# Transformer decoder layer: self-attention, quantised cross-attention, routed experts

A Trainium2 kernel in raw Bass, and a series of changes to it. Each change is traced through the code, then its result is given.

The kernel runs a decoder layer over 16 batches, two to a tile of 128 rows, with one instruction stream per engine and counting semaphores between them. While batch b goes through the eight head pairs of cross-attention, twelve units project the context of batch b + 1 through the single PSUM bank `BANK_KV`: in each of three chunks, two key units and two value units. The tensor engine fills the bank and raises `unit_done`. The scalar and vector engines empty it into `k_two` or `v_sb` and raise `unit_out`, which releases the next unit and the sync engine's key transfers. Self-attention steps of the next tile and projection steps of the previous tile are placed between these by slot tables, and the expert stage follows after the last batch.

## The inputs

The reference program's inputs, by name, type and shape:

~~~text
x: float32 [16, 56, 256]
ctx_2048: float32 [16, 1500, 256]
L0_attn_w_qkv: float32 [768, 256]
L0_attn_w_out: float32 [256, 256]
L0_attn_w_c1: float32 [64, 256]
L0_attn_w_c2: float32 [1, 64]
L0_xattn_wq: float32 [256, 256]
L0_xattn_bq: float32 [256]
L0_xattn_wkv: float32 [512, 256]
L0_xattn_bkv: float32 [512]
L0_xattn_wp: float32 [256, 256]
L0_xattn_bp: float32 [256]
L0_ffn_gate_w: float32 [256, 8]
L0_ffn_gate_b: float32 [8]
L0_ffn_w1: float32 [8, 256, 1024]
L0_ffn_b1: float32 [8, 1024]
L0_ffn_w2: float32 [8, 1024, 256]
L0_ffn_b2: float32 [8, 256]
~~~

## The kernel

This version passes the check below. Parts that the changes do not touch are left out, as marked.

~~~python
from contextlib import ExitStack
import numpy as np
import concourse.bass as bass
from concourse import mybir
ALU = mybir.AluOpType
ACT = mybir.ActivationFunctionType
AX = mybir.AxisListType
F32 = mybir.dt.float32
F32R = mybir.dt.float32r
BF16 = mybir.dt.bfloat16
F16 = mybir.dt.float16
U32 = mybir.dt.uint32
I32 = mybir.dt.int32
B, S, D = 16, 56, 256
M = 1500
H, DH = 16, 16
E, F = 8, 1024
P = 128
CH = D // P
SP = 64
TILES = B * SP // P
HG = P // DH
PD = 2 * DH
KS = 3 * PD
KA = KS + 2
PAIRS = H // 2
QW = 2 * S
VW = DH + 1
CHUNKS, MC = 3, 500
MT = 125
TPC = MC // MT
UNITS = 4 * CHUNKS
FT = F // P
EARLY_W1, EARLY_W2 = 6, 3
A_STEPS = 15
GT = 2 * B * S // P + E - 1
DUMP = GT * P
EPS = 1e-5
ROUND = 12582912.0
SHIFT = 4096.0
MASKED = -1e30
BANK_S = 0
BANK_T = 3
BANK_O = 5
BANK_KV = 6
XG_BANK, Y_BANK = 0, 1
H_BANK, TH_BANK = 2, 4
BANK_A = 7
def decoder_layer(nc, x_tok, x_T, ctx_T, w_qkv_T, w_out_T, wq, bq_row, w_kv_T, bk_col, bv_row, wp, bp_row,
                  gate_w, gate_b_row, w1, b1, w2, b2, rope_cos, rope_sin, head_mask, pair_mask, causal, ident, iota_row, sel,
                  before, valid, dump, iota_tiles, out):
    with ExitStack() as ctx:
        def sb(name, shape, dt=F32):
            return ctx.enter_context(nc.sbuf_tensor(name, shape, dt))[:]
        def sem(name):
            return ctx.enter_context(nc.semaphore(name))
        ps = ctx.enter_context(nc.psum_tensor("ps", [P, 8, 512], F32))
# ... lines 58 to 87 left out
        def sb(name, shape, dt=F32):
            return attention.enter_context(nc.sbuf_tensor(name, shape, dt))[:]
# ... lines 90 to 204 left out
        k_hi_done = sem("k_hi_done")
        unit_out = sem("unit_out")
        s_done = sem("s_done")
        max_done = sem("max_done")
# ... lines 209 to 290 left out
        m1_done = sem("m1_done")
        hb_done = sem("hb_done")
        gelu_done = sem("gelu_done")
        th_done = sem("th_done")
        hT_act = sem("hT_act")
        hT_dve = sem("hT_dve")
        m2_done = sem("m2_done")
        y_ready = sem("y_ready")
        gathered = [sem(f"gathered{t}") for t in range(TILES)]
        f_sum = sem("f_sum")
        f_stat = sem("f_stat")
        f_var = sem("f_var")
        f_rstd = sem("f_rstd")
        f_out = sem("f_out")
        k_dram = nc.dram_tensor("k_dram", (CH, P, 2, MC), F16).ap()
        xs = nc.dram_tensor("xs", (DUMP + 2 * TILES * P, D), F32).ap()
        ys = nc.dram_tensor("ys", (GT * P, D), F32).ap()
        xs_tiles = xs[0:DUMP].rearrange("(g p) n -> g p n", p=P)
        ys_tiles = ys.rearrange("(g p) n -> g p n", p=P)
        FOR_KV = [(wkv_raw, w_kv_T), (bk_sb[:], bk_col), (bv_b[:], bv_row)]
        FOR_DEC = [(wqkv_sb[:], w_qkv_T), (cos_sb[:], rope_cos), (sin_sb[:], rope_sin), (id32[:], ident),
                   (hmask[:], head_mask), (pmask[:], pair_mask), (causal_sb[:], causal), (wout_sb[:], w_out_T)]
        SMALL = [(w_nat[0], wq), (w_nat[1], wp), (bq_b[:], bq_row), (bp_b[:], bp_row), (gw_sb[:], gate_w),
                 (gb_b[:], gate_b_row), (sel_sb[:], sel), (before32, before), (valid_sb[:], valid),
                 (dump_sb[:], dump), (iota_t[:], iota_tiles), (iota8[:], iota_row)]
        def unit_slots(slot):
            edges = [0, 2, 3, 5, 6, 8, 9, 11, UNITS]
            us = list(range(edges[slot - 1], edges[slot]))
            return us[:1], us[1:]
        B_SLOTS = {3: 0, 5: 1, 6: 2, 9: 3, 10: 4, 11: 5}
        A_AT = {s: s - 1 if s < 6 else s - 2 for s in range(1, 2 + A_STEPS) if s != 6}
        A_AT_ACT = {s: k for s, k in A_AT.items() if k not in (4, 9)} | {6: 4, 12: 9}
        block = ctx.enter_context(nc.Block())
        at = {}
        @block.vector
        def _(dve):
            V = nc.vector
            def quantise(src, am, s, rs, t1, dst, own, n, rows):
                shape = [P, rows, D]
                V.tensor_reduce(am, src, AX.X, ALU.max, apply_absolute_value=True).then_inc(own, 1)
                dve.wait_ge(own, n + 1)
                V.tensor_scalar(s, am, 1.0 / 127.0, 1e-8, ALU.mult, ALU.max).then_inc(own, 1)
                dve.wait_ge(own, n + 2)
                V.reciprocal(rs, s).then_inc(own, 1)
                dve.wait_ge(own, n + 3)
                V.tensor_tensor(t1, src, rs.unsqueeze(2).to_broadcast(shape), ALU.mult).then_inc(own, 1)
                dve.wait_ge(own, n + 4)
                V.tensor_scalar(t1, t1, ROUND, ROUND - 127.0, ALU.add, ALU.max).then_inc(own, 1)
                dve.wait_ge(own, n + 5)
                V.tensor_scalar(dst, t1, ROUND + 127.0, ROUND, ALU.min, ALU.subtract).then_inc(own, 1)
            dve.wait_ge(kv_in, 16 * len(FOR_KV))
            V.tensor_copy(wkv_hi[:], wkv_raw).then_inc(set_dve, 1)
            dve.wait_ge(set_dve, 1)
            V.tensor_tensor(wkv_lo[:], wkv_raw, wkv_hi[:].bitcast(F32), ALU.subtract).then_inc(set_dve, 1)
            def weights_to_int8(n):
                quantise(w_nat[n], w_am[:, :, n], w_s[:, :, n], w_rs[:, :, n], w_t[n], w_int[n], set_dve, 2 + 8 * n, CH)
                for c in range(CH):
                    V.tensor_scalar(w_diag[n][:, c], id32[:], w_s[:, c, n:n + 1], None, ALU.mult).then_inc(set_dve, 1)
            def ctx_hi_step(b, j, c, first=False):
                k = (CHUNKS * j + c) % 2
                dve.wait_ge(ctx_in[k], 8 * (CHUNKS * b + c - k) + 16)
                if not first:
                    dve.wait_ge(unit_done, 4 * (CHUNKS * b + c - 1))
                V.tensor_copy(ctx_hi[:, k], ctx_raw[:, k]).then_inc(ctx_hi_done, 1)
            def unit_step(b, par, u):
                c, g = u // 4, u % 4
                if g < 2:
                    dve.wait_ge(unit_done, UNITS * b + u + 1)
                    dve.wait_ge(k_hi_done, 2 * (CHUNKS * b + c) + g + 1)
                    V.scalar_tensor_tensor(k_two[:, g, 1], ps[:, BANK_KV, 0:MC], bk_sb[:, g:g + 1], k_two[:, g, 0],
                                           ALU.add, ALU.subtract).then_inc(unit_out, 1)
            def max_step(b, p):
                n = PAIRS * b + p + 1
                dve.wait_ge(s_done, n)
                V.tensor_reduce(negmax[0:QW], ps[0:QW, BANK_S:BANK_S + CHUNKS, 0:MC], AX.XY, ALU.max,
                                negate=True).then_inc(max_done, 1)
                dve.wait_ge(max_done, n)
                V.tensor_scalar(nm_row[0:QW, KS:KS + 1], negmax[0:QW], 1.0 / SHIFT, None, ALU.mult).then_inc(nm_hi_done, 1)
                dve.wait_ge(nm_hi_done, n)
                V.scalar_tensor_tensor(nm_row[0:QW, KS + 1:KA], negmax[0:QW], 1.0 / SHIFT, nm_row[0:QW, KS:KS + 1],
                                       ALU.mult, ALU.subtract).then_inc(nm_lo_done, 1)
            def o_step(b, par, t):
                rows = slice(SP * par, SP * par + S)
                dve.wait_ge(o_back_done, b + 1)
                o = ps[rows, BANK_O, 0:H * VW].rearrange("p (h d) -> p h d", d=VW)
                V.reciprocal(rsum[rows].unsqueeze(2), o[:, :, DH:VW]).then_inc(rsum_done, 1)
                dve.wait_ge(rsum_done, b + 1)
                dst = o_all[rows, bass.ds(t, 1)].rearrange("p a (h d) -> p (a h) d", h=H)
                V.tensor_tensor(dst, o[:, :, 0:DH], rsum[rows].unsqueeze(2).to_broadcast([S, H, DH]), ALU.mult).then_inc(o_read, 1)
                dve.wait_ge(o_read, b + 1)
                flat = o_all[rows, bass.ds(t, 1)].rearrange("p a n -> p (a n)")
                V.tensor_tensor(flat, flat, bv_b[rows], ALU.add).then_inc(o_done, 1)
# ... lines 383 to 460 left out
            def kbd_part(j):
                dve.wait_ge(a_qkT_done, 1)
                for g in range(CH):
                    V.tensor_tensor(a_kbd[:, j, g], a_qkT[:, CH + g, SP * j:SP * j + SP].unsqueeze(1).to_broadcast([P, HG, SP]),
                                    hmask[:].unsqueeze(2).to_broadcast([P, HG, SP]), ALU.mult).then_inc(a_kbd_done, 1)
            def b_step(k, t):
                if k == 2:
                    dve.wait_ge(b_p_done, t + 1)
                    V.scalar_tensor_tensor(b_y, ps[:, BANK_A, 0:D], b_s[:], swp_b[:], ALU.mult, ALU.mult).then_inc(b_sum, 1)
                elif k == 5:
                    dve.wait_ge(b_gate_done, t + 1)
                    V.tensor_tensor(lg_all[:, bass.ds(t, 1)].rearrange("p a e -> p (a e)"), ps[:, BANK_A, 0:E], gb_b[:],
                                    ALU.add).then_inc(b_lg_done, 1)
                    dve.wait_ge(b_x2_kept, t + 1)
# ... lines 475 to 504 left out
            def unit_steps(b, j, us, ctx_on):
                for u in us:
                    unit_step(b, j, u)
                    if u % 4 == 3:
                        c = u // 4
                        if c == 0:
                            ctx_hi_step(b, j, 2)
                        elif ctx_on:
                            ctx_hi_step(b + 1, 1 - j, c - 1)
            def batch(b, j, t, t_next, units_on, t_before):
                ctx_on = t_next is not None
                for slot in range(1, PAIRS + 1):
                    early, late = unit_slots(slot) if units_on else ([], [])
                    if slot < PAIRS:
                        max_step(b, slot)
                    elif units_on:
                        max_step(b + 1, 0)
                    if slot == 2 and not (isinstance(b, int) and b == 0):
                        o_step(b - 1, 1 - j, t - 1 + j)
                    ak, bk = A_AT.get(PAIRS * j + slot, -1), B_SLOTS.get(PAIRS * j + slot, -1)
                    if ak == 0:
                        unit_steps(b + 1, 1 - j, early, ctx_on)
                    if t_next is not None:
                        a_step(ak, t_next)
                    if ak != 0:
                        unit_steps(b + 1, 1 - j, early, ctx_on)
                    if t_before is not None:
                        b_step(bk, t_before)
                        b_tail(bk, t_before)
                    unit_steps(b + 1, 1 - j, late, ctx_on)
            ctx_hi_step(0, 0, 0, True)
            dve.wait_ge(ctx_hi_done, 1)
            V.tensor_tensor(ctx_lo[:, 0], ctx_raw[:, 0], ctx_hi[:, 0].bitcast(F32), ALU.subtract).then_inc(ctx_lo_done, 1)
            ctx_hi_step(0, 0, 1, True)
            dve.wait_ge(dec_in, 16 * len(FOR_DEC))
            for k in range(A_STEPS):
                if k < UNITS:
                    unit_steps(0, 0, [k], True)
                a_step(k, 0)
                if k == 2:
                    kbd_part(0)
                elif k == 3:
                    dve.wait_ge(small_in, 16 * len(SMALL))
                    weights_to_int8(0)
                elif k == 5:
                    weights_to_int8(1)
                elif k == 7:
                    dve.wait_ge(set_dve, 18)
                    dve.wait_ge(set_act, 4)
                    dve.wait_ge(set_pool, 15)
                    V.tensor_scalar(swq_b[:], swq_b[:], DH ** -0.5, None, ALU.mult).then_inc(set_dve, 1)
                    V.tensor_scalar(bq_b[:], bq_b[:], DH ** -0.5, None, ALU.mult).then_inc(set_dve, 1)
                    dve.wait_ge(set_dve, 20)
            max_step(0, 0)
            batch(0, 0, 0, 1, True, None)
            batch(1, 1, 0, 1, True, None)
            with dve.Fori(1, TILES - 1) as it:
                batch(2 * it, 0, it, it + 1, True, it - 1)
                batch(2 * it + 1, 1, it, it + 1, True, it - 1)
            batch(B - 2, 0, TILES - 1, None, True, TILES - 2)
            batch(B - 1, 1, TILES - 1, None, False, TILES - 2)
            o_step(B - 1, 1, TILES - 1)
            for k in range(6):
                b_step(k, TILES - 1)
                b_tail(k, TILES - 1)
            n = [0]
            def own(ins):
                ins.then_inc(p_dve, 1)
                n[0] += 1
            def settle():
                dve.wait_ge(p_dve, n[0])
            dve.wait_ge(b_lg_done, TILES)
            lg, top, sel1, sel2, slots = lg_all, sm8[:, 1], sm8[:, 3], sm8[:, 4], sm8[:, 5]
            for t in range(TILES):
                own(V.max(top[:, t], lg[:, t]))
            settle()
            for t in range(TILES):
                own(V.max_index(idx8[:, t], top[:, t], lg[:, t]))
            own(V.tensor_tensor(sm[:, 7], top[:, :, 1], top[:, :, 0], ALU.subtract))
            at["gaps"] = n[0]
            settle()
            own(V.tensor_copy(sm8[:, 2], idx8[:]))
# ... lines 587 to 666 left out
            around(0, first=True)
            with dve.Fori(1, GT - 3) as g:
                around(g)
            for left in (3, 2, 1):
                around(GT - left, left)
            def normalise(t):
                dve.wait_ge(f_rstd, t + 1)
                V.tensor_scalar(o_all[:, t], acc[:, t], mv8[:, t, 0:1], sm[:, 5, t:t + 1],
                                ALU.subtract, ALU.mult).then_inc(f_out, 1)
# ... lines 676 to 679 left out
                    dve.wait_ge(f_sum, 2 * t + k + 1)
                V.bn_stats(st8[:, t], acc[:, t]).then_inc(f_stat, 1)
                dve.wait_ge(f_stat, 2 * t + 1)
                V.bn_aggr(mv8[:, t], st8[:, t]).then_inc(f_stat, 1)
                dve.wait_ge(f_stat, 2 * t + 2)
                V.tensor_scalar(sm[:, 4, t:t + 1], mv8[:, t, 1:2], EPS, None, ALU.add).then_inc(f_var, 1)
                if t >= 3:
                    normalise(t - 3)
            for t in range(TILES - 3, TILES):
                normalise(t)
        @block.sync
        def _(sp):
            for dst, src in FOR_KV:
                sp.dma_start(dst, src[:]).then_inc(kv_in, 16)
            def load_x(t, first=False):
                if not first:
                    sp.wait_ge(a_y_done, t)
                sp.dma_start(a_x[:], x_tok[bass.ds(t, 1)].rearrange("a p n -> (a p) n")).then_inc(x_in, 16)
                sp.dma_start(a_xT[:], x_T[bass.ds(t, 1)].rearrange("a p c n -> (a p) c n")).then_inc(x_in, 16)
            def load_ctx(b, j, c, first=False):
                if not first:
                    sp.wait_ge(ctx_lo_done, CHUNKS * b + c - 1)
                sp.dma_start(ctx_raw[:, (CHUNKS * j + c) % 2], ctx_T[bass.ds(b, 1), c].rearrange("a p c n -> (a p) c n")).then_inc(ctx_in[(CHUNKS * j + c) % 2], 16)
            def k_chunk(b, par, c, ctx_next):
                for g in range(CH):
                    sp.wait_ge(unit_out, UNITS * b + 4 * c + g + 1)
                    sp.dma_start(k_dram[g], k_two[:, g]).then_inc(k_out[g], 16)
                    sp.wait_ge(k_out[g], 16 * (CHUNKS * b + c + 1))
                    for i, part in enumerate((0, 1, 0)):
                        sp.dma_start(k_st[PD * i:PD * i + PD, par, 4 * g:4 * g + 4, MC * c:MC * c + MC],
                                     k_dram[g, :, part].rearrange("(r d) n -> d r n", r=4)).then_inc(k_in[g], 16)
                    if g == 0 and ctx_next is not None:
                        load_ctx(ctx_next[0], ctx_next[1], c)
            load_ctx(0, 0, 0, True)
            load_x(0, True)
            for dst, src in FOR_DEC:
                sp.dma_start(dst, src[:]).then_inc(dec_in, 16)
            load_ctx(0, 0, 1, True)
            for dst, src in SMALL:
                sp.dma_start(dst, src[:]).then_inc(small_in, 16)
            load_ctx(0, 0, 2)
            sp.wait_ge(set_pool, 11)
            sp.dma_start(k_st[KS:KA].rearrange("p a r n -> p (a r) n")[:, 1:, 0:M],
                         k_st[KS:KA, 0, 0:1, 0:M].to_broadcast([KA - KS, 2 * PAIRS - 1, M])).then_inc(ones_in, 16)
            k_chunk(0, 0, 0, (1, 1))
            sp.wait_ge(set_pool, 5)
            sp.dma_start(xs_tiles.rearrange("g p n -> p g n"), zeros[:].unsqueeze(1).to_broadcast([P, GT, D])).then_inc(zeroed, 16)
            k_chunk(0, 0, 1, (1, 1))
            k_chunk(0, 0, 2, (1, 1))
            with sp.Fori(0, TILES - 1) as it:
                load_x(it + 1)
                for j in range(2):
                    for c in range(CHUNKS):
                        k_chunk(2 * it + 1 + j, 1 - j, c, (2 * it + 2 + j, j))
            for c in range(CHUNKS):
                k_chunk(B - 1, 1, c, None)
# ... lines 736 to 742 left out
            def load_xg(g):
                sp.dma_start(xg[:], xs_tiles[bass.ds(g, 1)].rearrange("a p n -> (a p) n")).then_inc(xg_in, 16)
            def load_b1(g):
                e = sp.value_load(e_tab[0:1, bass.ds(g, 1)], min_val=0, max_val=E - 1)
                sp.dma_start(b1_row[:], b1[bass.ds(e, 1)].to_broadcast([P, F])).then_inc(b1_in, 16)
            def load_b2(g):
                e = sp.value_load(e_tab[0:1, bass.ds(g, 1)], min_val=0, max_val=E - 1)
                sp.dma_start(b2_row[:], b2[bass.ds(e, 1)].to_broadcast([P, D])).then_inc(b2_in, 16)
# ... lines 751 to 761 left out
            def around(g, left=GT):
# ... lines 763 to 770 left out
                if left > 1:
                    load_b2(g + 1)
            with sp.Fori(0, GT - 3) as g:
                around(g)
            for left in (3, 2, 1):
# ... lines 776 to 782 left out
        def _(pool):
# ... lines 784 to 797 left out
            def ctx_lo_step(b, j, c, first=False):
                if not first:
                    pool.wait_ge(unit_done, 4 * (CHUNKS * b + c - 1))
                k = (CHUNKS * j + c) % 2
                pool.wait_ge(ctx_hi_done, CHUNKS * b + c + 1)
                nc.gpsimd.tensor_tensor(ctx_lo[:, k], ctx_raw[:, k], ctx_hi[:, k].bitcast(F32),
                                        ALU.subtract).then_inc(ctx_lo_done, 1)
            def kbd_step(t, batches=(0, 1)):
                pool.wait_ge(a_qkT_done, t + 1)
                for g in range(CH):
                    for j in batches:
                        nc.gpsimd.tensor_tensor(
                            a_kbd[:, j, g],
                            a_qkT[:, CH + g, SP * j:SP * j + SP].unsqueeze(1).to_broadcast([P, HG, SP]),
                            hmask[:].unsqueeze(2).to_broadcast([P, HG, SP]), ALU.mult).then_inc(a_kbd_done, 1)
            def rstd_step(t):
                pool.wait_ge(a_ln, 3 * t + 3)
                nc.gpsimd.tensor_tensor(a_rstd[:], a_ve[:], neg_half[:, 0:1], ALU.pow).then_inc(a_rstd_done, 1)
            def b_rstd_step(t):
                pool.wait_ge(b_ln, 3 * t + 3)
                nc.gpsimd.tensor_tensor(b_rstd[:], b_ve[:], neg_half[:, 0:1], ALU.pow).then_inc(b_rstd_done, 1)
# ... lines 819 to 839 left out
            for j in range(2):
                for h in range(2):
                    qbd_step(0, j, h, True)
            def iteration(it, t_before):
                ctx_lo_step(2 * it + 1, 1, 1)
                kbd_step(it + 1)
                ctx_lo_step(2 * it + 1, 1, 2)
                ctx_lo_step(2 * it + 2, 0, 0)
                if t_before is not None:
                    b_rstd_step(t_before)
                ctx_lo_step(2 * it + 2, 0, 1)
                rstd_step(it + 1)
                ctx_lo_step(2 * it + 2, 0, 2)
                ctx_lo_step(2 * it + 3, 1, 0)
                for j in range(2):
                    for h in range(2):
                        qbd_step(it + 1, j, h)
            iteration(0, None)
            with pool.Fori(1, TILES - 1) as it:
                iteration(it, it - 1)
            ctx_lo_step(B - 1, 1, 1)
            ctx_lo_step(B - 1, 1, 2)
# ... lines 862 to 880 left out
                    pool.wait_ge(w_late[e], 16 * (2 - early))
                nc.gpsimd.memset(w_mark[:, e:e + 1], 0.0).then_inc(w_ready, 1)
            pool.wait_ge(y_out, 16 * GT)
            def last_rstd(t):
                pool.wait_ge(f_var, t + 1)
                nc.gpsimd.tensor_tensor(sm[:, 5, t:t + 1], sm[:, 4, t:t + 1], neg_half[:, 0:1], ALU.pow).then_inc(f_rstd, 1)
            for t in range(TILES):
                for k in range(2):
                    nc.gpsimd.indirect_dma_start(
                        out=got[:, k, t], out_offset=None, in_=ys,
                        in_offset=bass.IndirectOffsetOnAxis(ap=slot_gather[:, t, k:k + 1], axis=0)).then_inc(gathered[t], 16)
                if t >= 3:
                    last_rstd(t - 3)
            for t in range(TILES - 3, TILES):
                last_rstd(t)
        @block.scalar
        def _(act):
            def copy(dst, src):
                return nc.scalar.copy(dst, src)
            def weights_step(n):
                act.wait_ge(set_pe, 2 * n + 2)
                copy((wqqT, wpqT)[n][:], ps[:, BANK_S + n].bitcast(BF16)[:, 0:CH * D].rearrange("p (c n) -> p c n", c=CH)).then_inc(set_act, 1)
                act.wait_ge(set_pe, 2 * n + 3)
                copy((swq_b, swp_b)[n][:], ps[:, BANK_T + n, 0:D]).then_inc(set_act, 1)
            def k_hi_step(b, u):
                c, g = u // 4, u % 4
                if not (isinstance(b, int) and b == 0 and c == 0):
                    act.wait_ge(k_in[g], 48 * (CHUNKS * b + c))
                act.wait_ge(unit_done, UNITS * b + u + 1)
                nc.scalar.activation(k_two[:, g, 0], ps[:, BANK_KV, 0:MC], ACT.Identity,
                                     bias=bk_sb[:, g:g + 1]).then_inc(k_hi_done, 1)
            def v_step(b, par, u):
                c, g = u // 4, u % 4
                m = TPC * c + 2 * (g - 2)
                act.wait_ge(unit_done, UNITS * b + u + 1)
                copy(v_sb[0:MT, par, m:m + 2, :, 0:DH],
                     ps[0:MT, BANK_KV].rearrange("p (t h d) -> p t h d", t=2, h=H)).then_inc(unit_out, 1)
            def units(b_next, par, us):
                for u in us:
                    if u % 4 < 2:
                        k_hi_step(b_next, u)
                    else:
                        v_step(b_next, par, u)
            def row_step(b, par, p):
                act.wait_ge(row_done, PAIRS * b + p + 1)
                copy(qbd[KS:KA, par, p], ps[KS:KA, BANK_T:BANK_T + 2, TPC * QW:TPC * QW + S]).then_inc(row_out, 1)
            def exp_step(b, p, g):
                n = CHUNKS * p + g
                act.wait_ge(st_done, CHUNKS * PAIRS * b + n + 1)
                nc.scalar.activation(pT[0:MT, p % 2, TPC * g:TPC * g + TPC],
                                     ps[0:MT, BANK_T + n % 2, 0:TPC * QW].rearrange("p (t n) -> p t n", t=TPC),
                                     ACT.Exp).then_inc(exp_done, 1)
            def oT_step(b, half):
                act.wait_ge(pv_done, PAIRS * b + 4 * half + 4)
                copy(oT_sb[:, 4 * half:4 * half + 4], ps[:, BANK_O, 0:4 * QW].rearrange("p (c n) -> p c n", c=4)).then_inc(oT_done, 1)
            def a_step(k, t):
                if k == 1:
                    act.wait_ge(a_v_done, t + 1)
                    for j in range(2):
                        for hp in range(2):
                            src = ps[SP * j:SP * j + SP, BANK_A, 0:D].rearrange("p (r h d) -> p r h d", r=PAIRS, h=2)
                            copy(a_vb[SP * hp:SP * hp + SP, :, j, DH * hp:DH * hp + DH], src[:, :, hp]).then_inc(a_vb_done, 1)
                elif k == 2:
                    act.wait_ge(a_tqk_done, t + 1)
                    copy(a_qkT, ps[:, BANK_A].rearrange("p (c n) -> p c n", c=4)).then_inc(a_qkT_done, 1)
                elif k == 4:
                    act.wait_ge(a_sub_done, t + 1)
                    nc.scalar.activation(a_p, a_p, ACT.Exp).then_inc(a_exp_done, 1)
                elif k in (5, 6):
                    act.wait_ge(a_tp_done, 2 * t + k - 4)
                    copy(a_pT[:, 4 * (k - 5):4 * (k - 5) + 4], ps[:, BANK_A].rearrange("p (c n) -> p c n", c=4)).then_inc(a_pT_done, 1)
                elif k == 8:
                    act.wait_ge(a_to_done, t + 1)
                    copy(a_oT, ps[:, BANK_A, 0:D].rearrange("p (c n) -> p c n", c=CH)).then_inc(a_oT_done, 1)
                elif k == 9:
                    act.wait_ge(a_x1_done, t + 1)
                    copy(x1_all[:, bass.ds(t, 1)].rearrange("p a n -> p (a n)"), a_x1).then_inc(a_x1_kept, 1)
                elif k == 11:
                    act.wait_ge(a_txq_done, t + 1)
                    copy(a_xqT[:], ps[:, BANK_A].bitcast(BF16)[:, 0:D].rearrange("p (c n) -> p c n", c=CH)).then_inc(a_xqT_done, 1)
                elif k in (13, 14):
                    h = k - 13
                    act.wait_ge(a_tq_done, 2 * t + h + 1)
                    copy(q_st[:, 4 * h:4 * h + 4], ps[0:KS, BANK_A].rearrange("p (r n) -> p r n", r=4)).then_inc(a_qhi_done, 1)
            def b_step(k, t):
                if k == 1:
                    act.wait_ge(b_toq_done, t + 1)
                    copy(b_oqT, ps[:, BANK_A].bitcast(BF16)[:, 0:D].rearrange("p (c n) -> p c n", c=CH)).then_inc(b_oqT_done, 1)
                elif k == 4:
                    act.wait_ge(b_tx2_done, t + 1)
                    copy(b_x2T, ps[:, BANK_A, 0:D].rearrange("p (c n) -> p c n", c=CH)).then_inc(b_x2T_done, 1)
                    copy(acc[:, bass.ds(t, 1)].rearrange("p a n -> p (a n)"), b_x2).then_inc(b_x2_kept, 1)
            def batch(b, j, t_next, units_on, t_before):
                for slot in range(1, PAIRS + 1):
                    p = slot - 1
                    early, late = unit_slots(slot) if units_on else ([], [])
                    row_step(b, j, p)
                    exp_step(b, p, 0)
                    exp_step(b, p, 1)
                    if t_next is not None:
                        a_step(A_AT_ACT.get(PAIRS * j + slot, -1), t_next)
                    units(b + 1, 1 - j, early)
                    exp_step(b, p, 2)
                    if slot == 1 and not (isinstance(b, int) and b == 0):
                        oT_step(b - 1, 1)
                    elif slot == 5:
                        oT_step(b, 0)
                    if t_before is not None:
                        b_step(B_SLOTS.get(PAIRS * j + slot, -1), t_before)
                    units(b + 1, 1 - j, late)
            act.wait_ge(kv_in, 16 * len(FOR_KV))
            for k in range(A_STEPS):
                if k < UNITS:
                    units(0, 0, [k])
                a_step(k, 0)
                if k in (4, 6):
                    weights_step(k // 2 - 2)
            batch(0, 0, 1, True, None)
            batch(1, 1, 1, True, None)
            with act.Fori(1, TILES - 1) as it:
                batch(2 * it, 0, it + 1, True, it - 1)
                batch(2 * it + 1, 1, it + 1, True, it - 1)
            batch(B - 2, 0, None, True, TILES - 2)
            batch(B - 1, 1, None, False, TILES - 2)
            oT_step(B - 1, 1)
            for k in range(6):
                b_step(k, TILES - 1)
            act.wait_ge(p_dve, at["gaps"])
            nc.scalar.activation(sm[:, 8], sm[:, 7], ACT.Exp).then_inc(p_act, 1)
            def xgT_step(g):
                act.wait_ge(tx_done, g + 1)
                copy(xgT[:], ps[:, XG_BANK, 0:D].rearrange("p (c n) -> p c n", c=CH)).then_inc(xgT_done, 1)
            def gelu_step(g):
                act.wait_ge(hb_done, 2 * g + 2)
                nc.scalar.activation(hg[:], hb[:], ACT.Gelu_apprx_tanh).then_inc(gelu_done, 1)
            def around(g, left=GT):
                act.wait_ge(th_done, 2 * g + 1)
                copy(hT[:, 0:4], ps[:, TH_BANK].rearrange("p (f n) -> p f n", f=4)).then_inc(hT_act, 1)
                if left > 1:
                    gelu_step(g + 1)
                if left > 2:
                    xgT_step(g + 2)
            xgT_step(0)
            gelu_step(0)
            xgT_step(1)
            with act.Fori(0, GT - 3) as g:
                around(g)
            for left in (3, 2, 1):
                around(GT - left, left)
        @block.tensor
        def _(pe):
            mm = nc.tensor.matmul
            def transpose(dst, src, n):
                return nc.tensor.transpose(dst, src, (id16 if src.dtype == BF16 else id32)[0:n, 0:n])
            def weights_step(n):
                pe.wait_ge(set_pool, 14)
                pe.wait_ge(set_dve, 2 + 8 * n + 6)
                for g in range(CH):
                    for c in range(CH):
                        last = transpose(ps[:, BANK_S + n].bitcast(BF16)[:, c * D + g * P:c * D + g * P + P],
                                         w_int[n][:, g, c * P:c * P + P], P)
                last.then_inc(set_pe, 1)
                pe.wait_ge(set_dve, 2 + 8 * n + 8)
                mm(ps[:, BANK_T + n, 0:D], ones[:], w_diag[n].rearrange("p c n -> p (c n)"), start=True, stop=True).then_inc(set_pe, 1)
            SPLIT = ((0, 0), (0, 1), (1, 0))
            def unit(b, j, u, first=False):
                c, g = u // 4, u % 4
                place = (CHUNKS * j + c) % 2
                cs, ws = (ctx_hi, ctx_lo), (wkv_hi, wkv_lo)
                pe.wait_ge(ctx_lo_done, CHUNKS * b + c + 1)
                if not first:
                    pe.wait_ge(unit_out, UNITS * b + u)
                if g < 2:
                    for i, (x, w) in enumerate(SPLIT):
                        for k in range(CH):
                            last = mm(ps[:, BANK_KV, 0:MC], ws[w][:, k, P * g:P * g + P], cs[x][:, place, k, :],
                                      start=(i == 0 and k == 0), stop=(i == 2 and k == CH - 1))
                else:
                    for m in range(2):
                        a = MT * (2 * (g - 2) + m)
                        for i, (x, w) in enumerate(SPLIT):
                            for k in range(CH):
                                last = mm(ps[0:MT, BANK_KV, D * m:D * m + D], cs[x][:, place, k, a:a + MT], ws[w][:, k, D:2 * D],
                                          start=(i == 0 and k == 0), stop=(i == 2 and k == CH - 1))
                last.then_inc(unit_done, 1)
            def scores(b, j, p, first=False):
                if p % 4 == 0:
                    pe.wait_ge(k_in[p // 4], 48 * CHUNKS * (b + 1))
                    pe.wait_ge(qbd_done, 2 * b + p // 4 + 1)
                if not first:
                    pe.wait_ge(max_done, PAIRS * b + p)
                for c in range(CHUNKS):
                    last = mm(ps[0:QW, BANK_S + c, 0:MC], qbd[0:KS, j, p].rearrange("p h s -> p (h s)"),
                              k_st[0:KS, j, p, MC * c:MC * c + MC], start=True, stop=True)
                last.then_inc(s_done, 1)
            def shift_row(b, p):
                pe.wait_ge(nm_lo_done, PAIRS * b + p + 1)
                if not (isinstance(b, int) and b == 0 and p == 0):
                    pe.wait_ge(exp_done, CHUNKS * (PAIRS * b + p))
                for hp in range(2):
                    last = mm(ps[0:KA, BANK_T + hp, TPC * QW:TPC * QW + S], nm_row[0:QW], id_f16[0:QW, S * hp:S * hp + S],
                              start=True, stop=True)
                last.then_inc(row_done, 1)
# ... lines 1084 to 1096 left out
            def pv(b, j, p):
                if p == 0:
                    pe.wait_ge(unit_out, UNITS * (b + 1))
                    if not (isinstance(b, int) and b == 0):
                        pe.wait_ge(o_read, b)
# ... lines 1102 to 1113 left out
            def o_back(b, j):
                pe.wait_ge(oT_done, 2 * b + 2)
                for h in range(H):
                    last = mm(ps[SP * j:SP * j + S, BANK_O, VW * h:VW * h + VW], oT_sb[:, h // 2, S * (h % 2):S * (h % 2) + S],
                              sel_sb[:, 0:VW], start=True, stop=True)
                last.then_inc(o_back_done, 1)
            def a_step(k, t, first=False):
                A = ps[:, BANK_A]
# ... lines 1122 to 1190 left out
            def b_step(k, t, beside=False):
                A = ps[:, BANK_A]
# ... lines 1193 to 1220 left out
            def b_over(k, t):
                if k in (1, 2, 4, 5):
                    pe.wait_ge({1: b_oqT_done, 2: b_sum, 4: b_x2T_done, 5: b_lg_done}[k], 3 * t + 1 if k == 2 else t + 1)
            def batch(b, j, t_next, units_on, t_before):
                later = not (isinstance(b, int) and b == 0)
                for slot in range(1, PAIRS + 1):
                    p = slot - 1
                    shift_row(b, p)
                    if slot < PAIRS:
                        scores(b, j, slot)
                    elif units_on:
                        scores(b + 1, 1 - j, 0)
                    early, late = unit_slots(slot) if units_on else ([], [])
                    if t_next is not None:
                        if t_before is not None:
                            b_over(B_SLOTS.get(PAIRS * j + slot - 1, -1), t_before)
                        a_step(A_AT.get(PAIRS * j + slot, -1), t_next)
                    scores_T(b, j, p, 0)
                    scores_T(b, j, p, 1)
                    if slot == 2 and later:
                        o_back(b - 1, 1 - j)
                    for u in early:
                        unit(b + 1, 1 - j, u)
                    scores_T(b, j, p, 2)
                    if slot > 1:
                        pv(b, j, p - 1)
                    elif later:
                        pv(b - 1, 1 - j, PAIRS - 1)
                    if t_before is not None:
                        b_step(B_SLOTS.get(PAIRS * j + slot, -1), t_before, t_next is not None)
                    for u in late:
                        unit(b + 1, 1 - j, u)
            pe.wait_ge(set_dve, 2)
            pe.wait_ge(set_pool, 12)
            for c in range(2):
                last = mm(ps[:, BANK_O, 2 * QW * c:2 * QW * c + 2 * QW], zeros[:, 0:P], zeros[:, 0:2 * QW], start=True, stop=True)
            last.then_inc(set_pe, 1)
            for k in range(A_STEPS):
                if k < UNITS:
                    unit(0, 0, k, k == 0)
                if k == 0:
                    pe.wait_ge(dec_in, 16 * len(FOR_DEC))
                a_step(k, 0, True)
                if k in (4, 6):
                    weights_step(k // 2 - 2)
            pe.wait_ge(set_act, 4)
            scores(0, 0, 0, True)
            batch(0, 0, 1, True, None)
            batch(1, 1, 1, True, None)
            with pe.Fori(1, TILES - 1) as it:
                batch(2 * it, 0, it + 1, True, it - 1)
                batch(2 * it + 1, 1, it + 1, True, it - 1)
            batch(B - 2, 0, None, True, TILES - 2)
            batch(B - 1, 1, None, False, TILES - 2)
            pv(B - 1, 1, PAIRS - 1)
            o_back(B - 1, 1)
            for k in range(6):
                b_step(k, TILES - 1)
            pe.wait_ge(p_dve, at["choices"])
            choices = oh16[:].rearrange("p t e -> p (t e)")
            mm(ps[:, 5, 0:TILES * E], before16[:], choices, start=True, stop=True).then_inc(p_pe, 1)
            mm(ps[:, 6, 0:TILES * E], ones16[:], choices, start=True, stop=True).then_inc(p_pe, 1)
            def expert_of(g):
                e = pe.value_load(e_tab[0:1, bass.ds(g, 1)], min_val=0, max_val=E - 1)
                pe.wait_ge(w_ready, e + 1)
                return e
            def tx(g):
                pe.wait_ge(xg_in, 16 * (g + 1))
                for c in range(CH):
                    last = transpose(ps[:, XG_BANK, P * c:P * c + P], xg[:, P * c:P * c + P], P)
                last.then_inc(tx_done, 1)
            def m1(g, e, i, first=False):
                if i == 0:
                    pe.wait_ge(xgT_done, g + 1)
                if not first:
# ... lines 1296 to 1301 left out
            def th(g):
                pe.wait_ge(gelu_done, g + 1)
                for f in range(FT):
                    last = transpose(ps[:, TH_BANK + f // 4, P * (f % 4):P * (f % 4) + P], hg[:, P * f:P * f + P], P)
                    if f % 4 == 3:
                        last.then_inc(th_done, 1)
# ... lines 1308 to 1332 left out
            around(0, first=True)
            with pe.Fori(1, GT - 3) as g:
                around(g)
            for left in (3, 2, 1):
                around(GT - left, left)
def dump_rows():
    row, tile, choice = np.ogrid[0:P, 0:TILES, 0:2]
    return np.where(row % SP < S, 0, DUMP + (choice * TILES + tile) * P + row).astype(np.float32)
def tables():
# ... lines 1342 to 1350 left out
    return {"rope_cos": cos, "rope_sin": np.ascontiguousarray(sin_pair), "head_mask": head, "pair_mask": pair, "causal": causal,
            "ident": np.eye(P, dtype=np.float32), "sel": np.tile(np.eye(32, dtype=np.float32), (P // 32, 1)),
# ... lines 1353 to 1356 left out
def kernel(x, ctx_2048, L0_attn_w_qkv, L0_attn_w_out, L0_attn_w_c1, L0_attn_w_c2, L0_xattn_wq, L0_xattn_bq,
           L0_xattn_wkv, L0_xattn_bkv, L0_xattn_wp, L0_xattn_bp, L0_ffn_gate_w, L0_ffn_gate_b, L0_ffn_w1, L0_ffn_b1,
           L0_ffn_w2, L0_ffn_b2):
    import concourse.bacc as bacc
    from concourse.bass_utils import run_bass_kernel_spmd
    def halves(a):
        return a.reshape(-1, P, a.shape[-1]).transpose(1, 0, 2)
    def rows(v):
        return np.broadcast_to(v.reshape(1, -1), (P, v.size))
# ... lines 1366 to 1384 left out
    args = {k: nc.dram_tensor(k, v.shape, mybir.dt.from_np(v.dtype), kind="ExternalInput").ap() for k, v in arrays.items()}
    out = nc.dram_tensor("out", (B, S, D), F32, kind="ExternalOutput").ap()
# ... lines 1387 to 1390 left out
~~~

## The check

Each version is built for the chip and then run in the instruction-level simulator with its race detector on. The run must end, and the outputs must be finite and agree with the reference within bounds. A version can fail by a data race (a PSUM bank conflict among them), a semaphore race, a deadlock, NaN or inf, wrong values, a read of memory that it has not written, or a refusal by the build. The simulator fills memory that was never written with NaN and refuses most reads of bytes that still belong to an earlier tile.

## Change 1, to the kernel above

~~~diff
--- before.py
+++ after.py
@@ -313,6 +313,7 @@
         SMALL = [(w_nat[0], wq), (w_nat[1], wp), (bq_b[:], bq_row), (bp_b[:], bp_row), (gw_sb[:], gate_w),
                  (gb_b[:], gate_b_row), (sel_sb[:], sel), (before32, before), (valid_sb[:], valid),
                  (dump_sb[:], dump), (iota_t[:], iota_tiles), (iota8[:], iota_row)]
+        ORDER = ((0, 2, 1, 3), (0, 1, 2, 3), (0, 2, 1, 3))
         def unit_slots(slot):
             edges = [0, 2, 3, 5, 6, 8, 9, 11, UNITS]
             us = list(range(edges[slot - 1], edges[slot]))
@@ -353,7 +354,7 @@
                     dve.wait_ge(unit_done, 4 * (CHUNKS * b + c - 1))
                 V.tensor_copy(ctx_hi[:, k], ctx_raw[:, k]).then_inc(ctx_hi_done, 1)
             def unit_step(b, par, u):
-                c, g = u // 4, u % 4
+                c, g = u // 4, ORDER[u // 4][u % 4]
                 if g < 2:
                     dve.wait_ge(unit_done, UNITS * b + u + 1)
                     dve.wait_ge(k_hi_done, 2 * (CHUNKS * b + c) + g + 1)
@@ -702,7 +703,7 @@
                 sp.dma_start(ctx_raw[:, (CHUNKS * j + c) % 2], ctx_T[bass.ds(b, 1), c].rearrange("a p c n -> (a p) c n")).then_inc(ctx_in[(CHUNKS * j + c) % 2], 16)
             def k_chunk(b, par, c, ctx_next):
                 for g in range(CH):
-                    sp.wait_ge(unit_out, UNITS * b + 4 * c + g + 1)
+                    sp.wait_ge(unit_out, UNITS * b + 4 * c + ORDER[c].index(g) + 1)
                     sp.dma_start(k_dram[g], k_two[:, g]).then_inc(k_out[g], 16)
                     sp.wait_ge(k_out[g], 16 * (CHUNKS * b + c + 1))
                     for i, part in enumerate((0, 1, 0)):
@@ -903,21 +904,21 @@
                 act.wait_ge(set_pe, 2 * n + 3)
                 copy((swq_b, swp_b)[n][:], ps[:, BANK_T + n, 0:D]).then_inc(set_act, 1)
             def k_hi_step(b, u):
-                c, g = u // 4, u % 4
+                c, g = u // 4, ORDER[u // 4][u % 4]
                 if not (isinstance(b, int) and b == 0 and c == 0):
                     act.wait_ge(k_in[g], 48 * (CHUNKS * b + c))
                 act.wait_ge(unit_done, UNITS * b + u + 1)
                 nc.scalar.activation(k_two[:, g, 0], ps[:, BANK_KV, 0:MC], ACT.Identity,
                                      bias=bk_sb[:, g:g + 1]).then_inc(k_hi_done, 1)
             def v_step(b, par, u):
-                c, g = u // 4, u % 4
+                c, g = u // 4, ORDER[u // 4][u % 4]
                 m = TPC * c + 2 * (g - 2)
                 act.wait_ge(unit_done, UNITS * b + u + 1)
                 copy(v_sb[0:MT, par, m:m + 2, :, 0:DH],
                      ps[0:MT, BANK_KV].rearrange("p (t h d) -> p t h d", t=2, h=H)).then_inc(unit_out, 1)
             def units(b_next, par, us):
                 for u in us:
-                    if u % 4 < 2:
+                    if ORDER[u // 4][u % 4] < 2:
                         k_hi_step(b_next, u)
                     else:
                         v_step(b_next, par, u)
@@ -1044,7 +1045,7 @@
                 mm(ps[:, BANK_T + n, 0:D], ones[:], w_diag[n].rearrange("p c n -> p (c n)"), start=True, stop=True).then_inc(set_pe, 1)
             SPLIT = ((0, 0), (0, 1), (1, 0))
             def unit(b, j, u, first=False):
-                c, g = u // 4, u % 4
+                c, g = u // 4, ORDER[u // 4][u % 4]
                 place = (CHUNKS * j + c) % 2
                 cs, ws = (ctx_hi, ctx_lo), (wkv_hi, wkv_lo)
                 pe.wait_ge(ctx_lo_done, CHUNKS * b + c + 1)
~~~

Inside the first and last context chunks the second key unit and the first value unit swap places, through a table `ORDER` that the engines' unit functions read. Two things are to be checked: whether the last `pv` that reads a half of `v_sb` finishes before `v_step` rewrites it, and whether each `unit_out` threshold in `k_chunk` is reached only after that `k_two` half is written.

`unit_slots(1)` returns early [0] and late [1], and `ORDER[0][1]` is 2. The first unit that refills `v_sb` half `1 - j` during batch b is therefore u = 1, since u = 0 is still a key unit. In slot 1 of the tensor engine's `batch`, `pv(b - 1, 1 - j, PAIRS - 1)` stands above `for u in late`. The Trainium skill's TensorE page states that matmuls start and complete in program order, so `unit_done` counts u = 1 only after that `pv` has finished. `v_step` waits for that count, so the old half has been read. During batch 0 the refilled half has no earlier `pv` reader.

`pe.wait_ge(unit_out, UNITS * b + u)` admits one unit at a time, so count `UNITS * b` + q + 1 means position q is emptied. For g = 1, `ORDER[c].index(g)` is 2 in chunks 0 and 2 and 1 in chunk 1; for g = 0 it is 0. At those positions `unit_step` has waited for `k_hi_done` at `2 * (CHUNKS * b + c) + g + 1`, valid because key 0 still precedes key 1, and has written the second part. Both parts of `k_two[:, g]` are complete before the transfer.

Verdict: it passes the check.

Result: the version passed the check.

## Change 2, on top of change 1

~~~diff
--- before.py
+++ after.py
@@ -559,7 +559,7 @@
             max_step(0, 0)
             batch(0, 0, 0, 1, True, None)
             batch(1, 1, 0, 1, True, None)
-            with dve.Fori(1, TILES - 1) as it:
+            for it in range(1, TILES - 1):
                 batch(2 * it, 0, it, it + 1, True, it - 1)
                 batch(2 * it + 1, 1, it, it + 1, True, it - 1)
             batch(B - 2, 0, TILES - 1, None, True, TILES - 2)
@@ -998,7 +998,7 @@
                     weights_step(k // 2 - 2)
             batch(0, 0, 1, True, None)
             batch(1, 1, 1, True, None)
-            with act.Fori(1, TILES - 1) as it:
+            for it in range(1, TILES - 1):
                 batch(2 * it, 0, it + 1, True, it - 1)
                 batch(2 * it + 1, 1, it + 1, True, it - 1)
             batch(B - 2, 0, None, True, TILES - 2)
@@ -1268,7 +1268,7 @@
             scores(0, 0, 0, True)
             batch(0, 0, 1, True, None)
             batch(1, 1, 1, True, None)
-            with pe.Fori(1, TILES - 1) as it:
+            for it in range(1, TILES - 1):
                 batch(2 * it, 0, it + 1, True, it - 1)
                 batch(2 * it + 1, 1, it + 1, True, it - 1)
             batch(B - 2, 0, None, True, TILES - 2)
~~~

The steady-state batch loops of the vector, scalar and tensor engines become Python loops, while the sync and pool engines keep `Fori`. Two things are to be checked: whether the `isinstance(b, int) and b == 0` guards select the same waits and steps for integer batches from 2 up, and whether the unrolled semaphore thresholds match the increments of the engines that still loop.

`TILES` is 8, so `range(1, TILES - 1)` gives `it` 1 to 6 and b 2 to 13. `shift_row`, `pv`, `k_hi_step` and the three `batch` functions all have guards that test `isinstance(b, int) and b == 0`. A loop expression fails the first half and an integer from 2 fails the second, so the value is False both ways. The shifted arguments, b + 1 from 3 to 14 and b - 1 from 1 to 12, never become 0 either. `t_before` is 0 at `it` = 1, and `if t_before is not None` accepts it.

The sync engine loops over `Fori(0, TILES - 1)` and handles two batches a trip. `k_hi_step` for batch 3, chunk 0 waits for `k_in[g]` at 48 * 9 = 432; batches 0 to 2 supply nine chunks of three 16-count transfers, which is 432. Each pool `iteration` makes six `ctx_lo_step` calls, from batch 2 * it + 1, chunk 1 to batch 2 * it + 3, chunk 0. The unrolled vector engine makes three `ctx_hi_step` calls a batch, six a trip. The constants equal the looping engines' counts.

Verdict: it passes the check.

Result: the version passed the check.

## Change 3, on top of change 2

~~~diff
--- before.py
+++ after.py
@@ -998,7 +998,7 @@
                     weights_step(k // 2 - 2)
             batch(0, 0, 1, True, None)
             batch(1, 1, 1, True, None)
-            for it in range(1, TILES - 1):
+            with act.Fori(1, TILES - 1) as it:
                 batch(2 * it, 0, it + 1, True, it - 1)
                 batch(2 * it + 1, 1, it + 1, True, it - 1)
             batch(B - 2, 0, None, True, TILES - 2)
~~~

The scalar engine's steady-state batch loop becomes a `Fori` again, while the vector and tensor engines keep unrolled Python loops. Two things are to be checked: whether the thresholds computed from the loop register in `k_hi_step`, `exp_step` and `oT_step` equal the counts the unrolled engines produce, and whether the `isinstance(b, int)` guards keep the needed waits and steps when `b` is symbolic.

The loop has `it` 1 to 6, and in the first trip's first `batch` call `units(b + 1, ...)` works on batch 3. There `k_hi_step` waits for `unit_done` at 12 * 3 + 0 + 1 = 37. The unrolled tensor engine has run 36 units for batches 0 to 2 and then `unit(3, 1, 0)`, which makes 37. In the other direction, `shift_row(2, 0)` waits for `exp_done` at 3 * 16 = 48, and the scalar engine has made three `exp_step` calls in each of 16 slots. `oT_step` half 0 asks for four `pv` of the batch in slot 5, where the tensor engine calls `pv` with p = 3. It raises `oT_done` twice a batch, as `pe.wait_ge(oT_done, 2 * b + 2)` expects. The counts agree.

With b built from the register, `isinstance(b, int)` is False. `k_hi_step` therefore keeps its `k_in[g]` wait, needed because the previous chunk's transfer may still be reading `k_two`. `batch` keeps `oT_step(b - 1, 1)` in slot 1, needed because every b here is at least 2. Halves are picked by the literal `j`, and tiles by `bass.ds(t, 1)`, so no guard or index loses its meaning.

Verdict: it passes the check.

Result: the version passed the check.

## Change 4, on top of change 1

~~~diff
--- before.py
+++ after.py
@@ -1045,7 +1045,7 @@
                 mm(ps[:, BANK_T + n, 0:D], ones[:], w_diag[n].rearrange("p c n -> p (c n)"), start=True, stop=True).then_inc(set_pe, 1)
             SPLIT = ((0, 0), (0, 1), (1, 0))
             def unit(b, j, u, first=False):
-                c, g = u // 4, ORDER[u // 4][u % 4]
+                c, g = u // 4, u % 4
                 place = (CHUNKS * j + c) % 2
                 cs, ws = (ctx_hi, ctx_lo), (wkv_hi, wkv_lo)
                 pe.wait_ge(ctx_lo_done, CHUNKS * b + c + 1)
~~~

The tensor engine's `unit` goes back to `u % 4` for choosing key or value products, while the other engines keep `ORDER`. Two things are to be checked: whether the product in `BANK_KV` at each `unit_done` count is the kind that `k_hi_step`, `v_step` and `unit_step` expect there, and whether every column of `BANK_KV` that `v_step` copies was written by that unit.

`ORDER[0]` is (0, 2, 1, 3). In batch 0, `unit` at u = 1 now computes g = 1, takes `if g < 2` and leaves the second key product in `BANK_KV`, raising `unit_done` to 2. On the scalar engine `units` reads `ORDER[0][1]`, which is 2, and calls `v_step`, whose wait `UNITS * b + u + 1` is 2 and passes. The bank holds keys where the reader expects values. At count 3 the kinds are crossed the other way.

`v_step` copies `ps[0:MT, BANK_KV]` viewed with t = 2, h = 16 and d = 16, which is 512 columns on 125 partitions. A value unit fills all 512 through its blocks `D * m:D * m + D`. The units run so far, u = 0 and u = 1, were both key units and wrote `ps[:, BANK_KV, 0:MC]`, columns 0 to 499. Columns 500 to 511 have never been written, and this copy reads them.

The crossed contents of `v_sb` and `k_two` are a second fault that would give wrong values on a chip too. The unwritten columns are met first, because the u = 1 copy is the first crossed access.

Verdict: it reads memory that it has not written, or goes out of bounds.

Result: the version read memory that it had not written, or went out of bounds.

~~~text
RuntimeError: Attempt to read data for psum tensor ps (id: 1) accessed memory that's partially uninitialized
~~~
